# Recommendation tower: embedding lookups, pairwise feature products and a three-layer perceptron

A Trainium2 kernel in raw Bass, and a series of changes to it. Each change is traced through the code, then its result is given.

The batch is cut into T = 4 tiles of 128 rows with F = 27 features. Fifteen features are fetched by indirect DMAs on gpsimd, transposed by the tensor engine and copied into ET; the other twelve come from one-hot matmuls against tables that the scalar and vector engines split into a high and a low part. For each tile, `product_unit` forms the pairwise products in psG, `unit_copies` on the vector and scalar engines moves them into one of two gram slots, and DMAs write them to `blocks` in DRAM and read them back as zT for the three layers. The tensor, vector and scalar engines walk one list, `steps`, and explicit semaphores order every hand-over between engines and DMAs.

## The inputs

The reference program's inputs, by name, type and shape:

~~~text
dense_ctx: float32 [512, 16]
ids: int32 [512, 27]
tbl_0: float32 [125000, 128]
tbl_1: float32 [12500, 128]
tbl_2: float32 [12500, 128]
tbl_3: float32 [1250, 128]
tbl_4: float32 [12500, 128]
tbl_5: float32 [1000, 128]
tbl_6: float32 [12500, 128]
tbl_7: float32 [1250, 128]
tbl_8: float32 [1250, 128]
tbl_9: float32 [12500, 128]
tbl_10: float32 [1000, 128]
tbl_11: float32 [12500, 128]
tbl_12: float32 [1000, 128]
tbl_13: float32 [1250, 128]
tbl_14: float32 [12500, 128]
tbl_15: float32 [1250, 128]
tbl_16: float32 [1250, 128]
tbl_17: float32 [1250, 128]
tbl_18: float32 [1250, 128]
tbl_19: float32 [12500, 128]
tbl_20: float32 [1250, 128]
tbl_21: float32 [1250, 128]
tbl_22: float32 [1250, 128]
tbl_23: float32 [1000, 128]
tbl_24: float32 [1000, 128]
tbl_25: float32 [1000, 128]
tbl_26: float32 [1250, 128]
W_top1: float32 [367, 512]
b_top1: float32 [512]
W_top2: float32 [512, 256]
b_top2: float32 [256]
W_top3: float32 [256, 1]
~~~

## The kernel

This version passes the check below.

~~~python
import concourse.bass as bass
from concourse import mybir
from contextlib import ExitStack
def dlrm_tower(nc, dense_rows, ids, picked_ids, gathered_tables, picked_tables,
               w1_chunks, b1_cols, w2, b2_cols, w3_cols, out):
    fp32 = mybir.dt.float32
    fp32r = mybir.dt.float32r
    i32 = mybir.dt.int32
    ALU = mybir.AluOpType
    ACT = mybir.ActivationFunctionType
    P = 128
    FG = len(gathered_tables)
    FP, B = picked_ids.shape
    F = FG + FP
    D = gathered_tables[0].shape[1]
    T = B // P
    S = 4
    G = P // S
    QUADS = [list(range(f, min(f + 4, FG))) for f in range(0, FG, 4)]
    NQ = len(QUADS)
    GB = 4
    GU = 2 * GB
    U = G // GU
    J = F - 1
    DN = dense_rows.shape[0]
    NB = F // WIDTH
    NC = len(CHUNKS)
    PAIR_ROWS = [sum(WIDTH * (end - first) for b, first, end in chunk) for chunk in CHUNKS]
    ROWS = PAIR_ROWS[:NC - 1] + [PAIR_ROWS[NC - 1] + DN]
    N1 = w2.shape[0] // P
    N2 = w2.shape[1] // P
    ORDER = [0, 2, 1, 3]
    V = P
    CH = [t.shape[0] // V for t in picked_tables]
    CM = max(CH)
    WARM_UP = 10
    BY_ACT = [2] * FP
    HOT_SPLIT = 3
    PAUSE = 448
    TABLES = 3
    RING = 10
    DUE = [2, 3, 4, 5, 7, 8, 9, 10, 11]
    DURING_PICKS = len(DUE)
    ctx = ExitStack()
    with ctx:
        def sb(name, shape, dt=fp32):
            return ctx.enter_context(nc.sbuf_tensor(name, shape, dt))
        def pb(name, shape, dt=fp32):
            return ctx.enter_context(nc.psum_tensor(name, shape, dt))
        def sem(name):
            return ctx.enter_context(nc.semaphore(name))
        ids_sb = sb("ids_sb", [P, T, FG], i32)
        pick_ids = sb("pick_ids", [V, TABLES, B], i32)
        row_int = sb("row_int", [V, 2, CM], i32)
        row_no = sb("row_no", [V, 2, CM])
        table = sb("table", [V, TABLES, CM, D])
        parts = sb("parts", [V, 2, 2, CM, D], fp32r)
        hot = sb("hot", [V, 2, CM, B], fp32r)
        ident = sb("ident", [P, P])
        pause = sb("pause", [P, PAUSE])
        rows = sb("rows", [P, RING, 4, D])
        ET = sb("ET", [P, T, G, F, S])
        gram = sb("gram", [S * J, 2, S, F, G])
        zT = sb("zT", [P, T, NC, P])
        w1_sb = sb("w1_sb", [P, NC, N1 * P])
        w2_sb = sb("w2_sb", [P, N1, N2 * P])
        w3_sb = sb("w3_sb", [P, N2])
        b1_sb = sb("b1_sb", [P, N1])
        b2_sb = sb("b2_sb", [P, N2])
        h1 = sb("h1", [P, N1, P])
        h2 = sb("h2", [P, N2, P])
        y_sb = table[0:1, 0, 0:B // D, :].rearrange("o a d -> o (a d)")
        psT = pb("psT", [P, 2, 4, P])
        psG = pb("psG", [P, 2, 2, 512])
        psH = pb("psH", [P, 2, 4, P])
        def h1_psum(t, n):
            return psG[:, n // 2, n % 2, 0:P] if t == T - 1 else psH[:, n // 2, n % 2, :]
        def h2_psum(t, n):
            return psH[:, n, 2, :] if t == T - 1 else psH[:, 0, 2 + n, :]
        def y_psum(t):
            return psH[0:1, 0 if t == T - 1 else 1, 3, :]
        psP = psG[:, :, 0, :]
        psN = psH[:, 1, 0, 0:2 * CM].rearrange("p (x c) -> p x c", x=2)
        blocks = nc.dram_tensor("pair_blocks", (T, NB, S, J, WIDTH * G), fp32, kind="Internal").ap()
        ids_in = sem("ids_in")
        paused = sem("paused")
        ident_zero = sem("ident_zero")
        ident_ready = sem("ident_ready")
        w1_in = sem("w1_in")
        w2_in = sem("w2_in")
        small_in = sem("small_in")
        dense_in = sem("dense_in")
        gathered = [[sem(f"gathered_{t}_{q}") for q in range(NQ)] for t in range(T)]
        pick_ids_in = [sem(f"pick_ids_in_{k}") for k in range(FP)]
        row_int_ready = sem("row_int_ready")
        row_no_ready = sem("row_no_ready")
        table_in = [sem(f"table_in_{k}") for k in range(FP)]
        distance_ready = sem("distance_ready")
        last_hot_ready = sem("last_hot_ready")
        hot_ready = sem("hot_ready")
        high_ready = sem("high_ready")
        first_half_ready = sem("first_half_ready")
        low_ready = sem("low_ready")
        filled = sem("filled")
        picked = sem("picked")
        picked_out = sem("picked_out")
        et_dve = sem("et_dve")
        et_act = sem("et_act")
        multiplied = sem("multiplied")
        gram_dve = sem("gram_dve")
        gram_act = sem("gram_act")
        blocks_out = [sem(f"blocks_out_{t}") for t in range(T)]
        chunk_in = [[sem(f"chunk_in_{t}_{c}") for c in range(NC)] for t in range(T)]
        l1_done = sem("l1_done")
        l2_done = sem("l2_done")
        l3_done = sem("l3_done")
        h1_dve = sem("h1_dve")
        h1_act = sem("h1_act")
        h2_dve = sem("h2_dve")
        h2_act = sem("h2_act")
        y_ready = sem("y_ready")
        out_done = sem("out_done")
        def write_blocks(eng, t, s):
            src = gram[s:S * J:S, t % 2, s, :, :].rearrange("i (b j) g -> i b (j g)", b=NB)
            eng.dma_start(blocks[t, :, s, :, :].rearrange("b i x -> i b x"), src).then_inc(blocks_out[t], 16)
        def read_pairs(eng, t, c):
            r = 0
            for b, first, end in CHUNKS[c]:
                n = WIDTH * (end - first)
                src = blocks[t, b, :, first:end, :].rearrange("s i (j g) -> (i j) s g", g=G)
                eng.dma_start(zT[r:r + n, t, c, :].rearrange("r (s g) -> r s g", s=S), src).then_inc(chunk_in[t][c], 16)
                r += n
        def row_number(k, c):
            return row_no[:, int(CH[k] != min(CH)), c:c + 1]
        BY_DVE = [n >= DURING_PICKS and n % 2 == 0 for n in range(T * NQ)]
        def wait_copied(eng, n):
            if sum(BY_DVE[:n]):
                eng.wait_ge(et_dve, sum(BY_DVE[:n]))
            if n - sum(BY_DVE[:n]):
                eng.wait_ge(et_act, n - sum(BY_DVE[:n]))
        def quad_views(n):
            fs = QUADS[n % NQ]
            return (ET[:, n // NQ, :, fs[0]:fs[-1] + 1, :],
                    psT[:, n % 2, 0:len(fs), :].rearrange("d f (s g) -> d g f s", s=S))
        def unit_views(m, bank):
            t, u = divmod(m, U)
            g = GU * u + GB * bank
            return (gram[:, t % 2, :, :, g:g + GB].rearrange("p s j g -> p g j s"),
                    psG[0:S * J, m % 2, bank, 0:GB * S * F].rearrange("p (g j s) -> p g j s", j=F, s=S))
        def units(t):
            return [("unit", U * t + u) for u in range(U)]
        def quads(a, b):
            return [("quad", n) for n in range(a, b)]
        def mlp(t):
            return [("layer1", t), ("layer2", t), ("layer2_end", t)]
        steps = units(0) + quads(9, 10) + units(1) + quads(10, 12) + mlp(0) + units(2)
        steps += quads(12, 13) + [("layer3", 0)] + quads(13, 14) + mlp(1) + quads(14, 16) + [("layer3", 1)] + units(3)
        steps += mlp(2) + [("chunk", 0), ("layer3", T - 2), ("chunk", 1), ("chunk", 2),
("chunk", 3), ("relu1", T - 1), ("layer2", T - 1), ("layer3", T - 1)]
        block = ctx.enter_context(nc.Block())
        @block.sync
        def _(sp):
            sp.dma_start(ids_sb[:, :, :], ids).then_inc(ids_in, 16)
            for k in range(FP):
                if k >= TABLES:
                    sp.wait_ge(hot_ready, 2 * (k - TABLES + 1))
                    sp.wait_ge(last_hot_ready, sum(BY_ACT[:k - TABLES + 1]))
                if k >= 1:
                    sp.dma_start(pick_ids[:, k % TABLES, :], picked_ids[k].partition_broadcast(V)
                                 ).then_inc(pick_ids_in[k], 16)
                if k >= TABLES:
                    sp.wait_ge(low_ready, k - TABLES + 1)
                sp.dma_start(table[:, k % TABLES, 0:CH[k], :],
                             picked_tables[k].rearrange("(p c) d -> p c d", c=CH[k])).then_inc(table_in[k], 16)
            sp.dma_start(w1_sb[:, :, :], w1_chunks).then_inc(w1_in, 16)
            sp.dma_start(zT[PAIR_ROWS[NC - 1]:ROWS[NC - 1], :, NC - 1, :],
                         dense_rows.rearrange("k (t p) -> k t p", p=P)).then_inc(dense_in, 16)
            sp.dma_start(w2_sb[:, :, :], w2.rearrange("(k p) n -> p k n", p=P)).then_inc(w2_in, 16)
            sp.dma_start(b1_sb[:, :], b1_cols).then_inc(small_in, 16)
            sp.dma_start(b2_sb[:, :], b2_cols).then_inc(small_in, 16)
            sp.dma_start(w3_sb[:, :], w3_cols).then_inc(small_in, 16)
            for t in range(T):
                sp.wait_ge(gram_dve, U * (t + 1))
                sp.wait_ge(gram_act, U * (t + 1))
                for x in range(S if t < T - 1 else S // 2):
                    write_blocks(sp, t, x)
                sp.wait_ge(blocks_out[t], 16 * S)
                for c in range(NC) if t < T - 1 else (0, 2):
                    read_pairs(sp, t, c)
            sp.wait_ge(y_ready, T)
            sp.dma_start(out.rearrange("b o -> o b"), y_sb[:, :]).then_inc(out_done, 16)
            sp.wait_ge(out_done, 16)
        @block.gpsimd
        def _(pool):
            pool.memset(ident[:, :], 0.0).then_inc(ident_zero, 1)
            pool.wait_ge(ident_zero, 1)
            pool.affine_select(out=ident[:, :], in_=ident[:, :], compare_op=ALU.not_equal, fill=1.0, base=0,
                               pattern=[[-1, P]], channel_multiplier=1).then_inc(ident_ready, 1)
            for x, chunks in enumerate((min(CH), max(CH))):
                pool.iota(row_int[:, x, :], pattern=[[1, CM]], base=0, channel_multiplier=chunks
                          ).then_inc(row_int_ready, 1)
            pool.wait_ge(ids_in, 16)
            pauses = 0
            for n in range(T * NQ):
                t, q = divmod(n, NQ)
                if n >= RING:
                    pool.wait_ge(filled, n - RING + 1)
                for x, f in enumerate(QUADS[q]):
                    pool.indirect_dma_start(
                        out=rows[:, n % RING, x, :], out_offset=None, in_=gathered_tables[f],
                        in_offset=bass.IndirectOffsetOnAxis(ap=ids_sb[:, t, f:f + 1], axis=0),
                    ).then_inc(gathered[t][q], 16)
                    if pauses:
                        pool.wait_ge(paused, pauses)
                    pool.memset(pause[:, :], 0.0).then_inc(paused, 1)
                    pauses += 1
            pool.wait_ge(blocks_out[T - 1], 16 * S)
            read_pairs(pool, T - 1, 3)
            read_pairs(pool, T - 1, 1)
        @block.tensor
        def _(pe):
            def transposes(n):
                t, q = divmod(n, NQ)
                pe.wait_ge(gathered[t][q], 16 * len(QUADS[q]))
                if n >= 2:
                    wait_copied(pe, n - 1)
                for x, f in enumerate(QUADS[q]):
                    last = pe.transpose(psT[:, n % 2, x, :], rows[:, n % RING, x, :], ident[:, :])
                last.then_inc(filled, 1)
            def pick(k):
                if k >= 2:
                    pe.wait_ge(picked_out, k - 1)
                for x, ready in enumerate((high_ready, low_ready)):
                    if k == 0 and x == 0:
                        pe.wait_ge(first_half_ready, 1)
                    else:
                        pe.wait_ge(ready, k + 1)
                    for c in range(CH[k]):
                        if k == 0 and x == 0 and c == CH[k] // 2:
                            pe.wait_ge(high_ready, 1)
                        if x == 0:
                            own = CH[k] - BY_ACT[k]
                            if c < own:
                                pe.wait_ge(hot_ready, 2 * k + (1 if c < HOT_SPLIT else 2))
                            else:
                                pe.wait_ge(last_hot_ready, sum(BY_ACT[:k]) + c - own + 1)
                        last = pe.matmul(psP[:, k % 2, :], parts[:, k % 2, x, c, :], hot[:, k % 2, c, :],
                                         start=x == 0 and c == 0, stop=x == 1 and c == CH[k] - 1)
                last.then_inc(picked, 1)
            def product_unit(m):
                t, u = divmod(m, U)
                if u == 0:
                    wait_copied(pe, NQ * (t + 1))
                if m == 0:
                    pe.wait_ge(picked_out, FP)
                for x in range(GU):
                    if x % GB == 0 and m >= 2:
                        pe.wait_ge(gram_dve if x == 0 else gram_act, m - 1)
                    group = ET[:, t, GU * u + x, :, :].rearrange("d f s -> d (f s)")
                    o = psG[0:S * J, m % 2, x // GB, S * F * (x % GB):S * F * (x % GB + 1)]
                    last = pe.matmul(o, group[:, 0:S * J], group, start=True, stop=True)
                    if (x + 1) % GB == 0:
                        last.then_inc(multiplied, 1)
            def layer1(t):
                for c in range(NC):
                    pe.wait_ge(chunk_in[t][c], 16 * len(CHUNKS[c]))
                if t == 0:
                    pe.wait_ge(w1_in, 16)
                    pe.wait_ge(dense_in, 16)
                else:
                    pe.wait_ge(y_ready, t)
                for n in range(N1):
                    for c in range(NC):
                        last = pe.matmul(psH[:, n // 2, n % 2, :], w1_sb[0:ROWS[c], c, P * n:P * (n + 1)],
                                         zT[0:ROWS[c], t, c, :], start=c == 0, stop=c == NC - 1)
                    if n % 2 == 1:
                        last.then_inc(l1_done, 1)
            def last_layer1(c):
                if c == 0:
                    pe.wait_ge(gram_dve, U * T)
                    pe.wait_ge(gram_act, U * T)
                pe.wait_ge(chunk_in[T - 1][c], 16 * len(CHUNKS[c]))
                for n in ORDER:
                    last = pe.matmul(psG[:, n // 2, n % 2, 0:P], w1_sb[0:ROWS[c], c, P * n:P * (n + 1)],
                                     zT[0:ROWS[c], T - 1, c, :], start=c == 0, stop=c == NC - 1)
                    if c == NC - 1:
                        last.then_inc(l1_done, 1)
            def layer2(t, outputs):
                if t == 0:
                    pe.wait_ge(w2_in, 16)
                if t < T - 1:
                    pe.wait_ge(h1_dve, 2 * (t + 1))
                if t < T - 1:
                    order = [(k, n) for n in outputs for k in range(N1)]
                else:
                    order = [(k, n) for n in outputs for k in ORDER]
                first, end = order[0][0], order[-1][0]
                for k, n in order:
                    pe.wait_ge(h1_dve if k < 2 else h1_act, 2 * t + 1 + k % 2)
                    last = pe.matmul(h2_psum(t, n), w2_sb[:, k, P * n:P * (n + 1)], h1[:, k, :],
                                     start=k == first, stop=k == end)
                    if k == end:
                        last.then_inc(l2_done, 1)
            def layer3(t):
                if t == 0:
                    pe.wait_ge(small_in, 48)
                for k in range(N2):
                    if k == 1 and t == T - 1:
                        pe.wait_ge(h2_act, 1)
                    else:
                        pe.wait_ge(h2_dve, N2 * t + k + 1)
                    last = pe.matmul(y_psum(t), w3_sb[:, k:k + 1], h2[:, k, :], start=k == 0, stop=k == N2 - 1)
                last.then_inc(l3_done, 1)
            pe.wait_ge(ident_ready, 1)
            for x in range(WARM_UP):
                pe.matmul(psH[:, 0, 0, :], ident[:, :], ident[:, :], start=True, stop=True)
            for x in range(FP):
                pick(x)
                for n in range(DURING_PICKS):
                    if DUE[n] == x:
                        transposes(n)
            for step, x in steps:
                if step == "unit":
                    product_unit(x)
                elif step == "quad":
                    transposes(x)
                elif step == "layer1":
                    layer1(x)
                elif step == "layer2":
                    layer2(x, range(1 if x < T - 1 else N2))
                elif step == "layer2_end":
                    layer2(x, range(1, N2))
                elif step == "layer3":
                    layer3(x)
                elif step == "chunk":
                    last_layer1(x)
        @block.vector
        def _(dve):
            def quad_copy(n):
                if BY_DVE[n]:
                    dve.wait_ge(filled, n + 1)
                    dve.tensor_copy(*quad_views(n)).then_inc(et_dve, 1)
            def make_hot(k):
                dve.wait_ge(pick_ids_in[k], 16)
                if k >= 2:
                    dve.wait_ge(picked, k - 1)
                own = CH[k] - BY_ACT[k]
                for first, end in ((0, HOT_SPLIT), (HOT_SPLIT, own)):
                    shape = [V, end - first, B]
                    numbers = psN[:, int(CH[k] != min(CH)), first:end]
                    dve.tensor_tensor(hot[:, k % 2, first:end, :], pick_ids[:, k % TABLES, :].unsqueeze(1).to_broadcast(shape),
                                      numbers.unsqueeze(2).to_broadcast(shape), ALU.is_equal).then_inc(hot_ready, 1)
            def split_low(k):
                dve.wait_ge(high_ready, k + 1)
                dve.tensor_tensor(parts[:, k % 2, 1, 0:CH[k], :], table[:, k % TABLES, 0:CH[k], :],
                                  parts[:, k % 2, 0, 0:CH[k], :], ALU.subtract).then_inc(low_ready, 1)
            def unit_copies(m):
                if m // U >= 2:
                    dve.wait_ge(blocks_out[m // U - 2], 16 * S)
                dve.wait_ge(multiplied, 2 * m + 1)
                dve.tensor_copy(*unit_views(m, 0)).then_inc(gram_dve, 1)
            def relu1(t):
                for n in range(2):
                    dve.wait_ge(l1_done, 2 * t + 1 + (2 * n if t == T - 1 else 0))
                    dve.tensor_scalar(h1[:, n, :], h1_psum(t, n), b1_sb[:, n:n + 1], 0.0, ALU.add, ALU.max
                                      ).then_inc(h1_dve, 1)
            def relu2(t):
                if t < T - 1:
                    dve.wait_ge(l2_done, N2 * (t + 1))
                else:
                    dve.wait_ge(l2_done, N2 * t + 1)
                for n in range(N2 if t < T - 1 else 1):
                    dve.tensor_scalar(h2[:, n, :], h2_psum(t, n), b2_sb[:, n:n + 1], 0.0, ALU.add, ALU.max
                                      ).then_inc(h2_dve, 1)
            def take_y(t):
                dve.wait_ge(l3_done, t + 1)
                dve.tensor_copy(y_sb[:, P * t:P * (t + 1)], y_psum(t)).then_inc(y_ready, 1)
            dve.wait_ge(row_no_ready, 2)
            for k in range(FP):
                make_hot(k)
                split_low(k)
            dve.wait_ge(small_in, 48)
            for step, x in steps:
                if step == "unit":
                    unit_copies(x)
                elif step == "quad":
                    quad_copy(x)
                elif step in ("layer1", "relu1"):
                    relu1(x)
                elif step == "layer2_end" or step == "layer2" and x == T - 1:
                    relu2(x)
                elif step == "layer3":
                    take_y(x)
        @block.scalar
        def _(act):
            def quad_copy(n):
                if not BY_DVE[n]:
                    act.wait_ge(filled, n + 1)
                    act.copy(*quad_views(n)).then_inc(et_act, 1)
            def pick_copy(k):
                act.wait_ge(picked, k + 1)
                act.copy(ET[:, :, :, FG + k, :], psP[:, k % 2, :].rearrange("d (t s g) -> d t g s", t=T, s=S)
                         ).then_inc(picked_out, 1)
            def split_high(k):
                act.wait_ge(table_in[k], 16)
                if k >= 2:
                    act.wait_ge(picked, k - 1)
                half = CH[k] // 2
                if k == 0:
                    act.copy(parts[:, k % 2, 0, 0:half, :], table[:, k % TABLES, 0:half, :]).then_inc(first_half_ready, 1)
                    act.copy(parts[:, k % 2, 0, half:CH[k], :], table[:, k % TABLES, half:CH[k], :]).then_inc(high_ready, 1)
                else:
                    act.copy(parts[:, k % 2, 0, 0:CH[k], :], table[:, k % TABLES, 0:CH[k], :]).then_inc(high_ready, 1)
            def make_last_hot(k):
                act.wait_ge(pick_ids_in[k], 16)
                chunks = range(CH[k] - BY_ACT[k], CH[k])
                for c in chunks:
                    act.activation(hot[:, k % 2, c, :], pick_ids[:, k % TABLES, :], ACT.Abs, bias=row_number(k, c),
                                   scale=-1.0).then_inc(distance_ready, 1)
                for x, c in enumerate(chunks):
                    act.wait_ge(distance_ready, sum(BY_ACT[:k]) + x + 1)
                    act.activation(hot[:, k % 2, c, :], hot[:, k % 2, c, :], ACT.Relu, bias=1.0, scale=-1.0
                                   ).then_inc(last_hot_ready, 1)
            def unit_copies(m):
                if m // U >= 2:
                    act.wait_ge(blocks_out[m // U - 2], 16 * S)
                act.wait_ge(multiplied, 2 * m + 2)
                act.copy(*unit_views(m, 1)).then_inc(gram_act, 1)
                if m == U * T - 1:
                    act.wait_ge(gram_act, U * T)
                    act.wait_ge(gram_dve, U * T)
                    for x in range(S // 2, S):
                        write_blocks(act, T - 1, x)
            def relu1(t):
                for n in range(2, 4):
                    act.wait_ge(l1_done, 2 * t + 2 + (2 * (n - 2) if t == T - 1 else 0))
                    act.activation(h1[:, n, :], h1_psum(t, n), ACT.Relu, bias=b1_sb[:, n:n + 1]).then_inc(h1_act, 1)
            def last_relu2():
                act.wait_ge(l2_done, N2 * T)
                act.activation(h2[:, 1, :], h2_psum(T - 1, 1), ACT.Relu, bias=b2_sb[:, 1:2]).then_inc(h2_act, 1)
            act.dma_start(pick_ids[:, 0, :], picked_ids[0].partition_broadcast(V)).then_inc(pick_ids_in[0], 16)
            act.wait_ge(row_int_ready, 2)
            act.copy(row_no[:, :, :], row_int[:, :, :]).then_inc(row_no_ready, 1)
            act.copy(psN, row_int[:, :, :]).then_inc(row_no_ready, 1)
            act.wait_ge(row_no_ready, 2)
            split_high(0)
            make_last_hot(0)
            for x in range(FP):
                if x + 1 < FP:
                    split_high(x + 1)
                    make_last_hot(x + 1)
                pick_copy(x)
                for n in range(DURING_PICKS):
                    if DUE[n] == x:
                        quad_copy(n)
            act.wait_ge(small_in, 48)
            for step, x in steps:
                if step == "unit":
                    unit_copies(x)
                elif step == "quad":
                    quad_copy(x)
                elif step in ("layer1", "relu1"):
                    relu1(x)
                elif step == "layer2" and x == T - 1:
                    last_relu2()
def feature_order(sizes, picked):
    by_size = sorted(range(len(sizes)), key=lambda f: (-sizes[f], f))
    gather, pick = by_size[:-picked], by_size[-picked:]
    return gather, pick[::-1]
def chunk_rows(features, n_dense):
    n = len(features)
    def pair(i, j):
        a, b = sorted((features[i], features[j]))
        return a * n - a * (a + 1) // 2 + b - a - 1 if i < j else -1
    chunks = [[pair(i, j) for b, first, end in chunk for i in range(first, end)
               for j in range(WIDTH * b, WIDTH * (b + 1))] for chunk in CHUNKS]
    chunks[-1] += [n * (n - 1) // 2 + x for x in range(n_dense)]
    return [c + [-1] * (128 - len(c)) for c in chunks]
PICKED = 12
WIDTH = 9
CHUNKS = [[(2, 0, 14)], [(1, 0, 14)], [(0, 0, 8), (1, 14, 17)], [(2, 14, 26)]]
def kernel(**inputs):
    import numpy as np
    import concourse.bacc as bacc
    from concourse.bass_utils import run_bass_kernel_spmd
    def columns(v):
        return np.ascontiguousarray(np.asarray(v).reshape(-1, 128).T)
    ids = np.asarray(inputs["ids"])
    n_dense = inputs["dense_ctx"].shape[1]
    gather, pick = feature_order([inputs[f"tbl_{f}"].shape[0] for f in range(ids.shape[1])], PICKED)
    w1 = np.asarray(inputs["W_top1"])
    w1_chunks = np.zeros((128, len(CHUNKS), w1.shape[1]), w1.dtype)
    for c, chunk in enumerate(chunk_rows(gather + pick, n_dense)):
        for p, row in enumerate(chunk):
            if row >= 0:
                w1_chunks[p, c] = w1[row]
    arrays = {
        "in_dense": np.ascontiguousarray(np.asarray(inputs["dense_ctx"]).T),
        "in_ids": np.ascontiguousarray(ids[:, gather].reshape(-1, 128, len(gather)).transpose(1, 0, 2)),
        "in_picked_ids": np.ascontiguousarray(ids[:, pick].T),
        "in_w1": w1_chunks,
        "in_b1": columns(inputs["b_top1"]),
        "in_w2": np.ascontiguousarray(inputs["W_top2"]),
        "in_b2": columns(inputs["b_top2"]),
        "in_w3": columns(inputs["W_top3"]),
    }
    for f in gather + pick:
        table = np.asarray(inputs[f"tbl_{f}"])
        if f in pick:
            table = np.concatenate([table, np.zeros((-len(table) % 128, table.shape[1]), table.dtype)])
        arrays[f"in_tbl_{f}"] = np.ascontiguousarray(table)
    nc = bacc.Bacc("TRN2", target_bir_lowering=False, num_devices=1)
    aps = {name: nc.dram_tensor(name, a.shape, mybir.dt.from_np(a.dtype), kind="ExternalInput").ap()
           for name, a in arrays.items()}
    out = nc.dram_tensor("out_y", (ids.shape[0], 1), mybir.dt.float32, kind="ExternalOutput").ap()
    dlrm_tower(nc, aps["in_dense"], aps["in_ids"], aps["in_picked_ids"],
               [aps[f"in_tbl_{f}"] for f in gather], [aps[f"in_tbl_{f}"] for f in pick],
               aps["in_w1"], aps["in_b1"], aps["in_w2"], aps["in_b2"], aps["in_w3"], out)
    r = run_bass_kernel_spmd(nc, [arrays], core_ids=[0])
    return r.results[0]["out_y"]
~~~

## The check

Each version is built for the chip and then run in the instruction-level simulator with its race detector on. The run must end, and the outputs must be finite and agree with the reference within bounds. A version can fail by a data race (a PSUM bank conflict among them), a semaphore race, a deadlock, NaN or inf, wrong values, a read of memory that it has not written, or a refusal by the build. The simulator fills memory that was never written with NaN and refuses most reads of bytes that still belong to an earlier tile.

## Change 1, to the kernel above

~~~diff
--- before.py
+++ after.py
@@ -36,10 +36,10 @@
     WARM_UP = 10
     BY_ACT = [2] * FP
     HOT_SPLIT = 3
-    PAUSE = 448
+    PAUSE = 320
     TABLES = 3
     RING = 10
-    DUE = [2, 3, 4, 5, 7, 8, 9, 10, 11]
+    DUE = [2, 3, 5, 5, 7, 8, 10, 10, 11]
     DURING_PICKS = len(DUE)
     ctx = ExitStack()
     with ctx:
@@ -60,7 +60,7 @@
         pause = sb("pause", [P, PAUSE])
         rows = sb("rows", [P, RING, 4, D])
         ET = sb("ET", [P, T, G, F, S])
-        gram = sb("gram", [S * J, 2, S, F, G])
+        gram = sb("gram", [P, 2, S, F, G])
         zT = sb("zT", [P, T, NC, P])
         w1_sb = sb("w1_sb", [P, NC, N1 * P])
         w2_sb = sb("w2_sb", [P, N1, N2 * P])
@@ -81,7 +81,7 @@
             return psH[0:1, 0 if t == T - 1 else 1, 3, :]
         psP = psG[:, :, 0, :]
         psN = psH[:, 1, 0, 0:2 * CM].rearrange("p (x c) -> p x c", x=2)
-        blocks = nc.dram_tensor("pair_blocks", (T, NB, S, J, WIDTH * G), fp32, kind="Internal").ap()
+        blocks = nc.dram_tensor("pair_blocks", (T, NB, S, P // S, WIDTH * G), fp32, kind="Internal").ap()
         ids_in = sem("ids_in")
         paused = sem("paused")
         ident_zero = sem("ident_zero")
@@ -121,7 +121,7 @@
         y_ready = sem("y_ready")
         out_done = sem("out_done")
         def write_blocks(eng, t, s):
-            src = gram[s:S * J:S, t % 2, s, :, :].rearrange("i (b j) g -> i b (j g)", b=NB)
+            src = gram[s:P:S, t % 2, s, :, :].rearrange("i (b j) g -> i b (j g)", b=NB)
             eng.dma_start(blocks[t, :, s, :, :].rearrange("b i x -> i b x"), src).then_inc(blocks_out[t], 16)
         def read_pairs(eng, t, c):
             r = 0
~~~

The change gives gram all P partitions and blocks P // S rows per slice, makes write_blocks copy every gram partition, shortens PAUSE and moves some entries of DUE. Two things are to be checked: whether every gram partition that write_blocks reads has been written by then, and whether the two views that unit_views returns cover the same number of partitions.

gram is written only by `unit_copies`, the vector engine taking bank 0 and the scalar engine bank 1 of each unit. The source is `psG[0:S * J, ...]`. F is 27, three blocks of WIDTH 9, so J is 26 and S * J is 104; the matmul's stationary operand `group[:, 0:S * J]` likewise yields 104 output partitions. No memset touches gram. `write_blocks` now reads `gram[s:P:S, ...]`, 32 partitions per slice, of which the last six lie at 104 or above. No data is produced for those partitions, which would be a fault when the kernel runs.

The build comes before any run. gram is now `[P, 2, S, F, G]`, and the unchanged line `gram[:, t % 2, :, :, g:g + GB]` takes all 128 partitions of it. The second view of `unit_views` is still `psG[0:S * J, ...]`, with 104. The first entry of `steps` is a unit, so the vector block asks for `dve.tensor_copy(*unit_views(m, 0))` with 128 destination and 104 source partitions. The operands do not match, and the copy cannot be built.

Verdict: the build refuses it.

Result: the version was refused by the build.

~~~text
AssertionError: tensor_copy partition size mismatch: AP[0] has 128 partitions, AP[1] has 104 partitions
  line 516, in kernel: dlrm_tower(nc, aps["in_dense"], aps["in_ids"], aps["in_picked_ids"],
  line 337, in dlrm_tower: @block.vector
  line 385, in _: unit_copies(x)
  line 361, in unit_copies: dve.tensor_copy(*unit_views(m, 0)).then_inc(gram_dve, 1)
~~~

## Change 2, to the kernel above

~~~diff
--- before.py
+++ after.py
@@ -36,10 +36,10 @@
     WARM_UP = 10
     BY_ACT = [2] * FP
     HOT_SPLIT = 3
-    PAUSE = 448
+    PAUSE = 320
     TABLES = 3
     RING = 10
-    DUE = [2, 3, 4, 5, 7, 8, 9, 10, 11]
+    DUE = [2, 3, 5, 5, 7, 8, 10, 10, 11]
     DURING_PICKS = len(DUE)
     ctx = ExitStack()
     with ctx:
@@ -60,7 +60,7 @@
         pause = sb("pause", [P, PAUSE])
         rows = sb("rows", [P, RING, 4, D])
         ET = sb("ET", [P, T, G, F, S])
-        gram = sb("gram", [S * J, 2, S, F, G])
+        gram = sb("gram", [P, 2, S, F, G])
         zT = sb("zT", [P, T, NC, P])
         w1_sb = sb("w1_sb", [P, NC, N1 * P])
         w2_sb = sb("w2_sb", [P, N1, N2 * P])
@@ -81,9 +81,11 @@
             return psH[0:1, 0 if t == T - 1 else 1, 3, :]
         psP = psG[:, :, 0, :]
         psN = psH[:, 1, 0, 0:2 * CM].rearrange("p (x c) -> p x c", x=2)
-        blocks = nc.dram_tensor("pair_blocks", (T, NB, S, J, WIDTH * G), fp32, kind="Internal").ap()
+        blocks = nc.dram_tensor("pair_blocks", (T, NB, S, P // S, WIDTH * G), fp32, kind="Internal").ap()
         ids_in = sem("ids_in")
         paused = sem("paused")
+        gram0_zero = sem("gram0_zero")
+        gram1_zero = sem("gram1_zero")
         ident_zero = sem("ident_zero")
         ident_ready = sem("ident_ready")
         w1_in = sem("w1_in")
@@ -121,7 +123,7 @@
         y_ready = sem("y_ready")
         out_done = sem("out_done")
         def write_blocks(eng, t, s):
-            src = gram[s:S * J:S, t % 2, s, :, :].rearrange("i (b j) g -> i b (j g)", b=NB)
+            src = gram[s:P:S, t % 2, s, :, :].rearrange("i (b j) g -> i b (j g)", b=NB)
             eng.dma_start(blocks[t, :, s, :, :].rearrange("b i x -> i b x"), src).then_inc(blocks_out[t], 16)
         def read_pairs(eng, t, c):
             r = 0
@@ -145,7 +147,7 @@
         def unit_views(m, bank):
             t, u = divmod(m, U)
             g = GU * u + GB * bank
-            return (gram[:, t % 2, :, :, g:g + GB].rearrange("p s j g -> p g j s"),
+            return (gram[0:S * J, t % 2, :, :, g:g + GB].rearrange("p s j g -> p g j s"),
                     psG[0:S * J, m % 2, bank, 0:GB * S * F].rearrange("p (g j s) -> p g j s", j=F, s=S))
         def units(t):
             return [("unit", U * t + u) for u in range(U)]
@@ -153,7 +155,7 @@
             return [("quad", n) for n in range(a, b)]
         def mlp(t):
             return [("layer1", t), ("layer2", t), ("layer2_end", t)]
-        steps = units(0) + quads(9, 10) + units(1) + quads(10, 12) + mlp(0) + units(2)
+        steps = units(0) + quads(9, 10) + units(1) + quads(10, 11) + mlp(0) + quads(11, 12) + units(2)
         steps += quads(12, 13) + [("layer3", 0)] + quads(13, 14) + mlp(1) + quads(14, 16) + [("layer3", 1)] + units(3)
         steps += mlp(2) + [("chunk", 0), ("layer3", T - 2), ("chunk", 1), ("chunk", 2),
 ("chunk", 3), ("relu1", T - 1), ("layer2", T - 1), ("layer3", T - 1)]
@@ -182,7 +184,7 @@
             for t in range(T):
                 sp.wait_ge(gram_dve, U * (t + 1))
                 sp.wait_ge(gram_act, U * (t + 1))
-                for x in range(S if t < T - 1 else S // 2):
+                for x in range(S):
                     write_blocks(sp, t, x)
                 sp.wait_ge(blocks_out[t], 16 * S)
                 for c in range(NC) if t < T - 1 else (0, 2):
@@ -199,6 +201,9 @@
             for x, chunks in enumerate((min(CH), max(CH))):
                 pool.iota(row_int[:, x, :], pattern=[[1, CM]], base=0, channel_multiplier=chunks
                           ).then_inc(row_int_ready, 1)
+            pool.wait_ge(row_int_ready, 2)
+            pool.memset(gram[96:P, 1, :, :, :], 0.0).then_inc(gram1_zero, 1)
+            pool.wait_ge(gram1_zero, 1)
             pool.wait_ge(ids_in, 16)
             pauses = 0
             for n in range(T * NQ):
@@ -375,11 +380,14 @@
             def take_y(t):
                 dve.wait_ge(l3_done, t + 1)
                 dve.tensor_copy(y_sb[:, P * t:P * (t + 1)], y_psum(t)).then_inc(y_ready, 1)
+            dve.memset(gram[96:P, 0, :, :, :], 0.0).then_inc(gram0_zero, 1)
             dve.wait_ge(row_no_ready, 2)
             for k in range(FP):
                 make_hot(k)
                 split_low(k)
             dve.wait_ge(small_in, 48)
+            dve.wait_ge(gram0_zero, 1)
+            dve.wait_ge(gram1_zero, 1)
             for step, x in steps:
                 if step == "unit":
                     unit_copies(x)
@@ -426,11 +434,6 @@
                     act.wait_ge(blocks_out[m // U - 2], 16 * S)
                 act.wait_ge(multiplied, 2 * m + 2)
                 act.copy(*unit_views(m, 1)).then_inc(gram_act, 1)
-                if m == U * T - 1:
-                    act.wait_ge(gram_act, U * T)
-                    act.wait_ge(gram_dve, U * T)
-                    for x in range(S // 2, S):
-                        write_blocks(act, T - 1, x)
             def relu1(t):
                 for n in range(2, 4):
                     act.wait_ge(l1_done, 2 * t + 2 + (2 * (n - 2) if t == T - 1 else 0))
@@ -454,6 +457,8 @@
                     if DUE[n] == x:
                         quad_copy(n)
             act.wait_ge(small_in, 48)
+            act.wait_ge(gram0_zero, 1)
+            act.wait_ge(gram1_zero, 1)
             for step, x in steps:
                 if step == "unit":
                     unit_copies(x)
~~~

The change widens gram to P partitions and blocks to P // S rows per slice, zeroes gram[96:P] with two memsets, moves all last-tile block writes to sync, retunes PAUSE and DUE, and moves quad 11 after mlp(0). Two things are to be checked: whether both memsets finish before any unit_copies writes those partitions, and whether every gram partition write_blocks reads has been written.

`unit_copies` writes `gram[0:S * J, ...]`, partitions 0 to 103, so it meets the memsets of `gram[96:P, ...]` in 96 to 103. The vector memset of slot 0 increments `gram0_zero`, and the gpsimd memset of slot 1 increments `gram1_zero`. The vector and scalar engines each wait for both at 1 just before their `steps` loop, the only place that calls `unit_copies`. No zero can land on top of a product.

A slice `gram[s:P:S, ...]` takes 32 partitions. Those below 104 come from `unit_copies`: four units of two banks of GB = 4 fill all 32 groups. Those from 104 up hold the zeros. sync waits for `gram_dve` and `gram_act` at `U * (t + 1)`, and every such increment follows the waits on the memsets, so all 32 are written.

sync now issues four writes per tile and the scalar engine none, which gives `blocks_out[t]` exactly the 64 that is waited for. Quad 11 still precedes `units(2)`, and no wait in `mlp(0)` depends on it. `DUE` still never decreases, so the tensor and scalar engines take quads 0 to 8 in one order.

Verdict: it passes the check.

Result: the version passed the check.

## Change 3, on top of change 2

~~~diff
--- before.py
+++ after.py
@@ -434,6 +434,11 @@
                     act.wait_ge(blocks_out[m // U - 2], 16 * S)
                 act.wait_ge(multiplied, 2 * m + 2)
                 act.copy(*unit_views(m, 1)).then_inc(gram_act, 1)
+                if m == U * T - 1:
+                    act.wait_ge(gram_act, U * T)
+                    act.wait_ge(gram_dve, U * T)
+                    for x in range(S // 2, S):
+                        write_blocks(act, T - 1, x)
             def relu1(t):
                 for n in range(2, 4):
                     act.wait_ge(l1_done, 2 * t + 2 + (2 * (n - 2) if t == T - 1 else 0))
@@ -457,8 +462,6 @@
                     if DUE[n] == x:
                         quad_copy(n)
             act.wait_ge(small_in, 48)
-            act.wait_ge(gram0_zero, 1)
-            act.wait_ge(gram1_zero, 1)
             for step, x in steps:
                 if step == "unit":
                     unit_copies(x)
~~~

The change makes the scalar engine write the last tile's upper two block slices again and drops its waits on gram0_zero and gram1_zero. Two things are to be checked: whether the scalar unit_copies stay ordered after both gram memsets, and whether each slice of blocks[T - 1] is written once, so that blocks_out[T - 1] at 16 * S means all have landed.

The scalar `unit_copies` writes `gram[0:S * J, ...]` and overlaps the memsets in partitions 96 to 103. It waits for `multiplied`, and `product_unit(0)` waits for `picked_out` at 12, hence for `hot_ready`, raised behind the vector memset. The Trainium skill's page "VectorE: DVE Perf Modes" holds an instruction whose output starts in another quadrant until earlier ones finish; the memset starts at 96 and hot at 0. gpsimd waits for `gram1_zero` before its first gather, and the products need quads from those gathers. Both memsets stay ordered.

For the last tile, sync runs `for x in range(S)` and writes slices 0 to 3. The scalar engine now writes slices 2 and 3 as well, into the same bytes of `blocks[T - 1]`. Before these writes each side waits for `gram_dve` and `gram_act` at 16, and neither waits for the other's `blocks_out[T - 1]`. The skill's page "DMA: Bandwidth & Descriptors" says only a waited completion semaphore orders two DMAs, so slice 2 has two unordered writers. Six writes also add 96, so 64 can be reached while slice 0 or 1 is missing.

Verdict: it fails with a data race.

Result: the version failed with a data race.

~~~text
RaceCondition: Single-core race (core 0)
WRITE(pair_blocks) without proper synchronization with prior op WRITE(pair_blocks) that updates blocks_out_3 to 32, but this WRITE only waited on blocks_out_3 >= 0. Both are SDMA packets (numbered per (queue, engine) ring, over the whole run, in the order their producers registered them): prior is packets on HWDGE queue of Activation (qActDynamicHW) engines 0,1,2,3,4,5,6,7,8,9,10,11,12,13,14,15 (#1 on engine 0); current is packets on HWDGE queue of SP (qSPDynamicHW) engines 0,1,2,3,4,5,6,7,8,9,10,11,12,13,14,15 (#59 on engine 0): different DMA queues, and nothing but a waited semaphore orders  [cut]
[cut]
~~~

## Change 4, to the kernel above

~~~diff
--- before.py
+++ after.py
@@ -37,6 +37,8 @@
     BY_ACT = [2] * FP
     HOT_SPLIT = 3
     PAUSE = 448
+    POOL_AT = [0, 1, 4, 7, 11, 14, 18, 21, 25, 28, 32, 36]
+    OWN = [CH[k] - BY_ACT[k] - 1 for k in range(FP)]
     TABLES = 3
     RING = 10
     DUE = [2, 3, 4, 5, 7, 8, 9, 10, 11]
@@ -97,6 +99,7 @@
         table_in = [sem(f"table_in_{k}") for k in range(FP)]
         distance_ready = sem("distance_ready")
         last_hot_ready = sem("last_hot_ready")
+        pool_hot_ready = sem("pool_hot_ready")
         hot_ready = sem("hot_ready")
         high_ready = sem("high_ready")
         first_half_ready = sem("first_half_ready")
@@ -165,6 +168,7 @@
                 if k >= TABLES:
                     sp.wait_ge(hot_ready, 2 * (k - TABLES + 1))
                     sp.wait_ge(last_hot_ready, sum(BY_ACT[:k - TABLES + 1]))
+                    sp.wait_ge(pool_hot_ready, k - TABLES + 1)
                 if k >= 1:
                     sp.dma_start(pick_ids[:, k % TABLES, :], picked_ids[k].partition_broadcast(V)
                                  ).then_inc(pick_ids_in[k], 16)
@@ -192,6 +196,14 @@
             sp.wait_ge(out_done, 16)
         @block.gpsimd
         def _(pool):
+            def make_one_hot(k):
+                pool.wait_ge(pick_ids_in[k], 16)
+                if k == 0:
+                    pool.wait_ge(row_no_ready, 2)
+                if k >= 2:
+                    pool.wait_ge(picked, k - 1)
+                pool.tensor_scalar(hot[:, k % 2, OWN[k], :], pick_ids[:, k % TABLES, :], row_number(k, OWN[k]), None,
+                                   ALU.is_equal).then_inc(pool_hot_ready, 1)
             pool.memset(ident[:, :], 0.0).then_inc(ident_zero, 1)
             pool.wait_ge(ident_zero, 1)
             pool.affine_select(out=ident[:, :], in_=ident[:, :], compare_op=ALU.not_equal, fill=1.0, base=0,
@@ -200,7 +212,7 @@
                 pool.iota(row_int[:, x, :], pattern=[[1, CM]], base=0, channel_multiplier=chunks
                           ).then_inc(row_int_ready, 1)
             pool.wait_ge(ids_in, 16)
-            pauses = 0
+            pauses = gathers = 0
             for n in range(T * NQ):
                 t, q = divmod(n, NQ)
                 if n >= RING:
@@ -210,10 +222,14 @@
                         out=rows[:, n % RING, x, :], out_offset=None, in_=gathered_tables[f],
                         in_offset=bass.IndirectOffsetOnAxis(ap=ids_sb[:, t, f:f + 1], axis=0),
                     ).then_inc(gathered[t][q], 16)
-                    if pauses:
-                        pool.wait_ge(paused, pauses)
-                    pool.memset(pause[:, :], 0.0).then_inc(paused, 1)
-                    pauses += 1
+                    if gathers in POOL_AT:
+                        make_one_hot(POOL_AT.index(gathers))
+                    elif gathers > POOL_AT[-1]:
+                        if pauses:
+                            pool.wait_ge(paused, pauses)
+                        pool.memset(pause[:, :], 0.0).then_inc(paused, 1)
+                        pauses += 1
+                    gathers += 1
             pool.wait_ge(blocks_out[T - 1], 16 * S)
             read_pairs(pool, T - 1, 3)
             read_pairs(pool, T - 1, 1)
@@ -240,7 +256,9 @@
                             pe.wait_ge(high_ready, 1)
                         if x == 0:
                             own = CH[k] - BY_ACT[k]
-                            if c < own:
+                            if c == OWN[k]:
+                                pe.wait_ge(pool_hot_ready, k + 1)
+                            elif c < own:
                                 pe.wait_ge(hot_ready, 2 * k + (1 if c < HOT_SPLIT else 2))
                             else:
                                 pe.wait_ge(last_hot_ready, sum(BY_ACT[:k]) + c - own + 1)
@@ -344,8 +362,7 @@
                 dve.wait_ge(pick_ids_in[k], 16)
                 if k >= 2:
                     dve.wait_ge(picked, k - 1)
-                own = CH[k] - BY_ACT[k]
-                for first, end in ((0, HOT_SPLIT), (HOT_SPLIT, own)):
+                for first, end in ((0, HOT_SPLIT), (HOT_SPLIT, OWN[k])):
                     shape = [V, end - first, B]
                     numbers = psN[:, int(CH[k] != min(CH)), first:end]
                     dve.tensor_tensor(hot[:, k % 2, first:end, :], pick_ids[:, k % TABLES, :].unsqueeze(1).to_broadcast(shape),
~~~

The change moves one hot chunk per picked table from the vector engine to gpsimd, between gathers at the places in POOL_AT, signalled by pool_hot_ready. Two things are to be checked: whether every gather that transposes needs is issued before a make_one_hot wait depending on it, and whether each gpsimd hot write falls after the slot's last reader and before pick reads it.

Quads take 4, 4, 4 and 3 gathers per tile, and `make_one_hot(k)` follows gather `POOL_AT[k]`. For k >= 2 it waits for `picked` at k - 1, that is for `pick(k - 2)`. On the tensor engine that pick stands behind every `transposes(n)` with `DUE[n]` at most k - 3. For k = 5 this is quad 0, gathers 0 to 3, while `POOL_AT[5]` is 14. For k = 8 it is quads up to 3, ending at gather 14, against 25; for k = 11 it is quads up to 5, ending at gather 22, against 36. The needed gathers are always issued first. The `filled` waits begin with quad 10 at gather 38, after the twelfth one-hot.

The slot's last reader is `pick(k - 2)`, which raises `picked` to k - 1, exactly the value waited for. Vector stops at `OWN[k]` and scalar starts one chunk above, so the writers are disjoint. `pick(k)` waits for `pool_hot_ready` at k + 1 when c is `OWN[k]`. sync also waits for `pool_hot_ready` at k - 2 before refilling the pick_ids slot that `make_one_hot(k - 3)` read.

Verdict: it passes the check.

Result: the version passed the check.

## Change 5, to the kernel above

~~~diff
--- before.py
+++ after.py
@@ -153,7 +153,7 @@
             return [("quad", n) for n in range(a, b)]
         def mlp(t):
             return [("layer1", t), ("layer2", t), ("layer2_end", t)]
-        steps = units(0) + quads(9, 10) + units(1) + quads(10, 12) + mlp(0) + units(2)
+        steps = units(0) + quads(9, 10) + units(1) + quads(10, 11) + mlp(0) + quads(11, 12) + units(2)
         steps += quads(12, 13) + [("layer3", 0)] + quads(13, 14) + mlp(1) + quads(14, 16) + [("layer3", 1)] + units(3)
         steps += mlp(2) + [("chunk", 0), ("layer3", T - 2), ("chunk", 1), ("chunk", 2),
 ("chunk", 3), ("relu1", T - 1), ("layer2", T - 1), ("layer3", T - 1)]
~~~

The change moves quad 11 in steps from before mlp(0) to after it, on every engine that walks the list. Two things are to be checked: whether mlp(0) can finish on all engines with quad 11 not yet transposed, and whether product_unit for the third tile still waits until the copy of quad 11 into ET is done.

`layer1(0)` waits for the four `chunk_in[0]` semaphores, `w1_in` and `dense_in`. sync fills the chunks after `gram_dve` and `gram_act` reach 4, which `units(0)` provides. `layer2(0)` needs `w2_in`, `h1_dve` at 2 and `h1_act` at 2. `BY_DVE[11]` is false, so quad 11 belongs to the scalar engine, whose `relu1(0)` now precedes `quad_copy(11)`; the vector engine does nothing for it. No wait in `mlp(0)` counts `filled` or a quad copy, so it finishes. The quad's gather waits for `filled` at 2, reached during the picks.

`transposes(11)` follows `layer2_end` and waits for `et_act` at 10, the copies of quads 0 to 9, all made earlier. It raises `filled` to 12, the value `quad_copy(11)` waits for. `units(2)` comes next. Its first `product_unit`, m = 8, calls `wait_copied(pe, NQ * (t + 1))` with 12: `et_dve` at 1 for quad 10 and `et_act` at 11. The scalar engine's eleven copies are quads 0 to 9 and quad 11, so the product cannot start before that copy is done.

Verdict: it passes the check.

Result: the version passed the check.

## Change 6, to the kernel above

This one passes the check and is taken as given; later changes start from it.

~~~diff
--- before.py
+++ after.py
@@ -145,7 +145,7 @@
         def unit_views(m, bank):
             t, u = divmod(m, U)
             g = GU * u + GB * bank
-            return (gram[:, t % 2, :, :, g:g + GB].rearrange("p s j g -> p g j s"),
+            return (gram[0:S * J, t % 2, :, :, g:g + GB].rearrange("p s j g -> p g j s"),
                     psG[0:S * J, m % 2, bank, 0:GB * S * F].rearrange("p (g j s) -> p g j s", j=F, s=S))
         def units(t):
             return [("unit", U * t + u) for u in range(U)]
~~~

## Change 7, on top of change 6

~~~diff
--- before.py
+++ after.py
@@ -36,10 +36,10 @@
     WARM_UP = 10
     BY_ACT = [2] * FP
     HOT_SPLIT = 3
-    PAUSE = 448
+    PAUSE = 320
     TABLES = 3
     RING = 10
-    DUE = [2, 3, 4, 5, 7, 8, 9, 10, 11]
+    DUE = [2, 3, 5, 5, 7, 8, 10, 10, 11]
     DURING_PICKS = len(DUE)
     ctx = ExitStack()
     with ctx:
@@ -60,7 +60,7 @@
         pause = sb("pause", [P, PAUSE])
         rows = sb("rows", [P, RING, 4, D])
         ET = sb("ET", [P, T, G, F, S])
-        gram = sb("gram", [S * J, 2, S, F, G])
+        gram = sb("gram", [P, 2, S, F, G])
         zT = sb("zT", [P, T, NC, P])
         w1_sb = sb("w1_sb", [P, NC, N1 * P])
         w2_sb = sb("w2_sb", [P, N1, N2 * P])
@@ -81,7 +81,7 @@
             return psH[0:1, 0 if t == T - 1 else 1, 3, :]
         psP = psG[:, :, 0, :]
         psN = psH[:, 1, 0, 0:2 * CM].rearrange("p (x c) -> p x c", x=2)
-        blocks = nc.dram_tensor("pair_blocks", (T, NB, S, J, WIDTH * G), fp32, kind="Internal").ap()
+        blocks = nc.dram_tensor("pair_blocks", (T, NB, S, P // S, WIDTH * G), fp32, kind="Internal").ap()
         ids_in = sem("ids_in")
         paused = sem("paused")
         ident_zero = sem("ident_zero")
@@ -121,7 +121,7 @@
         y_ready = sem("y_ready")
         out_done = sem("out_done")
         def write_blocks(eng, t, s):
-            src = gram[s:S * J:S, t % 2, s, :, :].rearrange("i (b j) g -> i b (j g)", b=NB)
+            src = gram[s:P:S, t % 2, s, :, :].rearrange("i (b j) g -> i b (j g)", b=NB)
             eng.dma_start(blocks[t, :, s, :, :].rearrange("b i x -> i b x"), src).then_inc(blocks_out[t], 16)
         def read_pairs(eng, t, c):
             r = 0
~~~

The change gives gram all P partitions and blocks P // S rows per slice, makes write_blocks copy every gram partition, shortens PAUSE and moves some entries of DUE. Two things are to be checked: whether transposes and quad_copy still take the quads in one agreed order under DUE, and whether every gram partition that write_blocks reads has been written.

The tensor engine scans n upward after `pick(x)`, and the scalar engine does the same after `pick_copy(x)`. `DUE` never decreases, so both take quads 0 to 8 in order, with quads 2 and 3 after pick 5 and quads 6 and 7 after pick 10. `transposes(3)` waits for `et_act` at 2, met after picks 2 and 3; `transposes(7)` waits for 6, met after pick 8. The order agrees and no wait closes on itself.

F is 27, so S * J is 104. gram now has 128 partitions, and its only writers are the `unit_copies` into `gram[0:S * J, ...]`, partitions 0 to 103. No memset covers the rest. `write_blocks` takes `gram[s:P:S, ...]`, 32 partitions per slice, and rows 26 to 31 of it are partitions 104 + s to 124 + s. The first call on sync, for tile 0 and slice 0, therefore reads six partitions of gram that nothing has written.

Every range in `CHUNKS` ends at 26 or below, so `read_pairs` never fetches those rows and no result uses them.

Verdict: it reads memory that it has not written, or goes out of bounds.

Result: the version read memory that it had not written, or went out of bounds.

~~~text
RuntimeError: Attempt to read data for sbuf tensor gram (id: 17) accessed memory that's partially uninitialized
~~~
